# A change to a kernel

A Trainium2 kernel in raw Bass. Each change is traced through the code before it is run; then its result is given, and at the end why.

## The reference

~~~python
import numpy as np
import jax
import jax.numpy as jnp
def _softmax(x, axis=-1):
    return jax.nn.softmax(x, axis=axis)
def _gelu(x):
    return jax.nn.gelu(x, approximate=True)
def _silu(x):
    return jax.nn.silu(x)
def _sigmoid(x):
    return jax.nn.sigmoid(x)
def _layernorm(x, axis=-1, eps=1e-05):
    m = jnp.mean(x, axis=axis, keepdims=True)
    v = jnp.var(x, axis=axis, keepdims=True)
    return (x - m) / jnp.sqrt(v + eps)
def _scatter_add(tgt, idx, src, axis=0):
    return tgt.at[idx].add(src)
def _segment_sum(src, seg, n):
    return jax.ops.segment_sum(src, seg, n)
kernel_name = 'mk_rec_standalone_d1_rec_r8_f1486a'
def setup_inputs(seed: int=0):
    np.random.seed(seed)
    _w = jnp.asarray
    def _rec_inputs():
        import jax
        import jax.numpy as jnp
        _rk = jax.random.key(seed)
        r_feature = -0.0002422 + 0.999987 * jax.random.normal(jax.random.fold_in(_rk, 1), (2048, 200, 64), jnp.float32)
        return r_feature
    r_feature = _rec_inputs()
    def _L0_rec_setup():
        import jax, jax.numpy as jnp
        import numpy as np
        B, F, E = (256, 200, 64)
        key = jax.random.key(seed)
        k1, k2 = jax.random.split(key)
        feature = jax.random.normal(k1, (B, F, E), dtype=jnp.float32)
        weight = 0.01 * jax.random.normal(k2, (F, E, E), dtype=jnp.float32)
        return {'feature': feature, 'weight': weight}
    _L0_rec_all = _L0_rec_setup()
    _L0_rec_in = {k: v for k, v in _L0_rec_all.items() if k in ('weight',)}
    del _L0_rec_all
    return {'r_feature': r_feature, 'L0_rec_weight': _L0_rec_in['weight']}
def reference(r_feature, L0_rec_weight):
    import jax
    import jax.numpy as jnp
    def _L0_rec_ref(feature, weight):
        import jax, jax.numpy as jnp
        import numpy as np
        B, F, E = (256, 200, 64)
        bilinear = jnp.einsum('bie,ied->bid', feature, weight)
        out = jnp.einsum('bid,bjd->bij', bilinear, feature)
        return out
    y = _L0_rec_ref(r_feature, L0_rec_weight)
    return y
_drawn_inputs = setup_inputs
def setup_inputs(seed=0):
    import zlib
    import numpy as np
    out = dict(_drawn_inputs(seed))
    spreads = {}
    factors = {}
    for name, (base, spread) in spreads.items():
        noise = np.random.default_rng([zlib.crc32(name.encode()), seed]).standard_normal(out[name].shape)
        drawn = base * np.exp(spread * noise) if base else spread * noise
        out[name] = jnp.asarray(drawn.astype(out[name].dtype))
    for name, factor in factors.items():
        out[name] = (out[name] * factor).astype(out[name].dtype)
    return out
~~~

## The kernel

This version passes the check below.

~~~python
from contextlib import ExitStack
import concourse.bass as bass
from concourse import mybir
from concourse.alu_op_type import AluOpType as ALU
F32 = mybir.dt.float32
def feature_interaction(nc, feature, weight, out):
    B, F, E = feature.shape
    NB = 128
    BLOCKS = B // NB
    FH = F // 2
    C = 4
    R = 4
    LINES = FH // C
    GROUPS = [8] * (FH // 8) + [FH % 8]
    NG = len(GROUPS)
    QUADS = NB // R
    PB = 2
    SETS_B = NB // PB
    XSLOTS = 2
    TILES = 4
    OSLOTS = 12
    WSLOTS = 3
    REST = 4
    FA = FH // 16 * 16
    BUNDLES = [range(2 * v, 2 * v + 2) for v in range(NG // 2 - 1)] + [range(NG // 2 * 2 - 2, NG)]
    NV = len(BUNDLES)
    XPAIRS = max(sum(GROUPS[u] for u in bundle) for bundle in BUNDLES)
    assert 2 * E == 128 and B % NB == 0 and FH % 8 == C and R == 2 * PB
    assert PB * F <= 512 and OSLOTS % REST == 0 and SETS_B % REST == 0
    feature_v = feature.rearrange("b f e -> b (f e)")
    weight_v = weight.rearrange("(m h) e d -> h e m d", h=2)
    out_v = out.rearrange("b (m h) j -> m b (h j)", h=2)
    transposed_at = {3: 0, 10: 1, 19: 2, 29: 3, 40: 4, 50: 5}
    weighed_at = {10: 0, 19: 1, 29: 2, 40: 3, 50: 4, 59: 5}
    assert sorted(transposed_at.values()) == sorted(weighed_at.values()) == list(range(NV))
    assert all(s // 2 + WSLOTS - 1 >= min(2 * BUNDLES[v][-1] + 1, LINES - 1) for s, v in transposed_at.items())
    assert all(PB * (s + 1) >= min(8 * BUNDLES[v][-1] + 8, FH) for s, v in weighed_at.items())
    uses = []
    for u in BUNDLES[0]:
        uses.append(("transposes", u))
    for v in range(NV):
        if v + 1 < NV:
            uses += [("transposes", u) for u in BUNDLES[v + 1]]
        uses += [("bilinear", u) for u in BUNDLES[v]]
    for n in range(BLOCKS):
        for s in range(SETS_B):
            uses.append(("scores", n * SETS_B + s))
            if n + 1 < BLOCKS and s in transposed_at:
                uses += [("transposes", (n + 1) * NG + u) for u in BUNDLES[transposed_at[s]]]
            if n + 1 < BLOCKS and s in weighed_at:
                uses += [("bilinear", (n + 1) * NG + u) for u in BUNDLES[weighed_at[s]]]
    turn = {use: k for k, use in enumerate(uses)}
    ctx = ExitStack()
    with ctx:
        def sbuf(name, shape):
            return ctx.enter_context(nc.sbuf_tensor(name, shape, F32))
        def sem(name):
            return ctx.enter_context(nc.semaphore(name))
        w = sbuf("w", [128, FH, E])
        ident = sbuf("ident", [128, 128])
        x = sbuf("x", [128, XSLOTS, 2 * E * XPAIRS])
        xt = sbuf("xt", [128, QUADS, QUADS, C, R])
        bl = sbuf("bl", [128, NB, NB])
        win = sbuf("win", [128, WSLOTS, R, F + 1])
        staging = sbuf("staging", [FH, OSLOTS, PB, 2, F])
        ps = [ctx.enter_context(nc.psum_tensor(f"ps{q}", [128, 2, 512], F32)) for q in range(TILES)]
        w_loaded = [sem(f"w_loaded{i}") for i in range(NG)]
        x_loaded = [sem(f"x_loaded{i}") for i in range(XSLOTS)]
        ident_zero = sem("ident_zero")
        ident_ready = sem("ident_ready")
        transposed = sem("transposed")
        xt_stored = sem("xt_stored")
        bilinear_done = sem("bilinear_done")
        bl_stored = sem("bl_stored")
        own_filled = sem("own_filled")
        win_filled = sem("win_filled")
        scores_done = sem("scores_done")
        staged_act = sem("staged_act")
        staged_dve = sem("staged_dve")
        out_written = [sem(f"out_written{i}") for i in range(OSLOTS)]
        rest_written = [sem(f"rest_written{i}") for i in range(OSLOTS // REST)]
        block = ctx.enter_context(nc.Block())
        def tile_of(what, at):
            return ps[turn[what, at] % TILES]
        def transpose_tile(n, u):
            cells = tile_of("transposes", n * NG + u)[:].rearrange("p l (k c r) -> p l k c r", c=C, r=R)
            return cells[:, 0:GROUPS[u] // C]
        def bilinear_tile(n, u):
            return tile_of("bilinear", n * NG + u)
        def line_of_xt(n, t):
            return xt[:, t, :, :, :] if n % 2 == 0 else xt[:, :, t, :, :]
        def group_of_xt(n, u):
            lines = slice(2 * u, 2 * u + GROUPS[u] // C)
            if n % 2 == 0:
                return xt[:, lines].rearrange("p l k c r -> p k l (c r)")
            return xt[:, :, lines].rearrange("p k l c r -> p k l (c r)")
        def quad_of_xt(n, k):
            return xt[:, 0:LINES, k, :, :] if n % 2 == 0 else xt[:, k, 0:LINES, :, :]
        def group_of_bl(n, u):
            if n % 2 == 0:
                return bl[:, 8 * u:8 * u + GROUPS[u], :]
            return bl[:, :, 8 * u:8 * u + GROUPS[u]]
        def row_of_bl(n, b):
            return bl[:, b, 0:FH] if n % 2 else bl[:, 0:FH, b]
        def staged_by_dve(s):
            return s % 3 == 2
        def wait_staged(engine, s):
            by_dve = (s + 1) // 3
            if staged_by_dve(s):
                engine.wait_ge(staged_dve, by_dve)
            else:
                engine.wait_ge(staged_act, s + 1 - by_dve)
        def wait_tile(engine, what, at):
            k = turn[what, at] - TILES
            if k < 0:
                return
            before, then = uses[k]
            if before == "transposes":
                engine.wait_ge(xt_stored, then + 1)
            elif before == "bilinear":
                engine.wait_ge(bl_stored, then + 1)
            else:
                wait_staged(engine, then)
        @block.sync
        def _(sp):
            def load_x(at):
                n, v = at // NV, at % NV
                if at >= XSLOTS:
                    before = at - XSLOTS
                    sp.wait_ge(transposed, before // NV * NG + BUNDLES[before % NV][-1] + 1)
                first, size = 16 * E * BUNDLES[v][0], 2 * E * sum(GROUPS[u] for u in BUNDLES[v])
                sp.dma_start(x[:, at % XSLOTS, 0:size],
                             feature_v[n * NB:(n + 1) * NB, first:first + size]
                             ).then_inc(x_loaded[at % XSLOTS], 16)
            def load_w(u):
                ms = slice(8 * u, 8 * u + GROUPS[u])
                for h in range(2):
                    sp.dma_start(w[64 * h:64 * h + 64, ms, :], weight_v[h, :, ms, :]).then_inc(w_loaded[u], 16)
            def store(s):
                slot = s % OSLOTS
                wait_staged(sp, s)
                sp.dma_start(out_v[0:FA, PB * s:PB * (s + 1), :], staging[0:FA, slot]
                             ).then_inc(out_written[slot], 16)
            for v in range(NV + XSLOTS):
                load_x(v)
                if v < NV:
                    for u in BUNDLES[v]:
                        load_w(u)
            for n in range(BLOCKS):
                for s in range(SETS_B):
                    store(n * SETS_B + s)
                    if s - 2 in transposed_at:
                        at = (n + 1) * NV + transposed_at[s - 2] + XSLOTS
                        if at < BLOCKS * NV:
                            load_x(at)
            for slot in range(OSLOTS):
                uses = (BLOCKS * SETS_B - slot + OSLOTS - 1) // OSLOTS
                sp.wait_ge(out_written[slot], 16 * uses)
                if slot % REST == REST - 1:
                    sp.wait_ge(rest_written[slot // REST], 16 * uses)
        @block.gpsimd
        def _(pool):
            nc.gpsimd.memset(ident[:], 0.0).then_inc(ident_zero, 1)
            pool.wait_ge(ident_zero, 1)
            nc.gpsimd.affine_select(out=ident[:], in_=ident[:], compare_op=ALU.not_equal, fill=1.0,
                                    base=0, pattern=[[-1, 128]], channel_multiplier=1
                                    ).then_inc(ident_ready, 1)
            def store_rest(s):
                slot, first = s % OSLOTS, s - REST + 1
                for t in range(first, s + 1):
                    wait_staged(pool, t)
                nc.gpsimd.dma_start(out_v[FA:FH, PB * first:PB * (s + 1), :],
                                    staging[FA:FH, slot - REST + 1:slot + 1].rearrange("p s b h j -> p (s b) (h j)")
                                    ).then_inc(rest_written[slot // REST], 16)
            for s in range(REST - 1, BLOCKS * SETS_B, REST):
                store_rest(s)
        @block.tensor
        def _(pe):
            def transposes(n, u):
                v = min(u // 2, NV - 1)
                at = n * NV + v
                if u == BUNDLES[v][0]:
                    pe.wait_ge(x_loaded[at % XSLOTS], 16 * (at // XSLOTS + 1))
                wait_tile(pe, "transposes", n * NG + u)
                for c in range(GROUPS[u]):
                    m = 8 * (u - BUNDLES[v][0]) + c
                    last = nc.tensor.transpose(transpose_tile(n, u)[:, c // C, :, c % C, :],
                                               x[:, at % XSLOTS, 2 * E * m:2 * E * (m + 1)], ident[:])
                last.then_inc(transposed, 1)
            def bilinear(n, u):
                pe.wait_ge(xt_stored, n * NG + u + 1)
                if n == 0:
                    pe.wait_ge(w_loaded[u], 32)
                wait_tile(pe, "bilinear", n * NG + u)
                for c in range(GROUPS[u]):
                    m = 8 * u + c
                    for h in range(2):
                        last = nc.tensor.matmul(bilinear_tile(n, u)[64 * h:64 * h + 64, c // 4, NB * (c % 4):NB * (c % 4 + 1)],
                                                w[64 * h:64 * h + 64, m, :],
                                                line_of_xt(n, m // C)[64 * h:64 * h + 64, :, m % C, :],
                                                start=True, stop=True)
                last.then_inc(bilinear_done, 1)
            def scores(n, k, i):
                s = n * SETS_B + 2 * k + i
                if k == 0 and i == 0:
                    pe.wait_ge(bl_stored, (n + 1) * NG)
                if i == 0:
                    pe.wait_ge(win_filled, n * QUADS + k + 1)
                tile = tile_of("scores", s)
                wait_tile(pe, "scores", s)
                for b in range(PB):
                    for h in range(2):
                        last = nc.tensor.matmul(tile[0:FH, h, F * b:F * (b + 1)],
                                                row_of_bl(n, R * k + PB * i + b)[64 * h:64 * h + 64],
                                                win[64 * h:64 * h + 64, (n * QUADS + k) % WSLOTS, PB * i + b,
                                                    1 - h:1 - h + F],
                                                start=True, stop=True)
                last.then_inc(scores_done, 1)
            pe.wait_ge(ident_ready, 1)
            for u in BUNDLES[0]:
                transposes(0, u)
            for v in range(NV):
                if v + 1 < NV:
                    for u in BUNDLES[v + 1]:
                        transposes(0, u)
                for u in BUNDLES[v]:
                    bilinear(0, u)
            for n in range(BLOCKS):
                for s in range(SETS_B):
                    scores(n, s // 2, s % 2)
                    if n + 1 < BLOCKS and s in transposed_at:
                        for u in BUNDLES[transposed_at[s]]:
                            transposes(n + 1, u)
                    if n + 1 < BLOCKS and s in weighed_at:
                        for u in BUNDLES[weighed_at[s]]:
                            bilinear(n + 1, u)
        def stage(engine, copy, staged, s):
            slot = s % OSLOTS
            engine.wait_ge(scores_done, s + 1)
            used = s // OSLOTS
            if used:
                engine.wait_ge(out_written[slot], 16 * used)
                engine.wait_ge(rest_written[slot // REST], 16 * used)
            copy(staging[:, slot, :, :, :].rearrange("p b h j -> p h b j"),
                 tile_of("scores", s)[0:FH, :, 0:PB * F].rearrange("p h (b j) -> p h b j", j=F)
                 ).then_inc(staged, 1)
        @block.scalar
        def _(act):
            def store_xt(n, u):
                act.wait_ge(transposed, n * NG + u + 1)
                lines = GROUPS[u] // C
                if n:
                    act.wait_ge(bilinear_done, n * NG)
                    act.wait_ge(own_filled, (n - 1) * QUADS + 2 * u + lines)
                nc.scalar.copy(group_of_xt(n, u), transpose_tile(n, u).rearrange("p l k c r -> p k l (c r)")
                               ).then_inc(xt_stored, 1)
            def store_bl(n, u):
                act.wait_ge(bilinear_done, n * NG + u + 1)
                if n:
                    act.wait_ge(scores_done, (n - 1) * SETS_B + 4 * u + GROUPS[u] // 2)
                cells = "p (c b) -> p c b" if n % 2 == 0 else "p (c b) -> p b c"
                weighed = bilinear_tile(n, u)[:].rearrange("p a c -> p (a c)")[:, 0:NB * GROUPS[u]]
                nc.scalar.copy(group_of_bl(n, u), weighed.rearrange(cells, b=NB)).then_inc(bl_stored, 1)
            for u in BUNDLES[0]:
                store_xt(0, u)
            for v in range(NV):
                if v + 1 < NV:
                    for u in BUNDLES[v + 1]:
                        store_xt(0, u)
                for u in BUNDLES[v]:
                    store_bl(0, u)
            for n in range(BLOCKS):
                for s in range(SETS_B):
                    if not staged_by_dve(n * SETS_B + s):
                        stage(act, nc.scalar.copy, staged_act, n * SETS_B + s)
                    if n + 1 < BLOCKS and s in transposed_at:
                        for u in BUNDLES[transposed_at[s]]:
                            store_xt(n + 1, u)
                    if n + 1 < BLOCKS and s in weighed_at:
                        for u in BUNDLES[weighed_at[s]]:
                            store_bl(n + 1, u)
        @block.vector
        def _(dve):
            def fill_own(q):
                n, k = q // QUADS, q % QUADS
                if k == 0:
                    dve.wait_ge(xt_stored, (n + 1) * NG)
                if q >= WSLOTS:
                    dve.wait_ge(scores_done, 2 * (q - WSLOTS) + 2)
                nc.vector.tensor_copy(win[:, q % WSLOTS, :, 1:F + 1:2].rearrange("p r (g c) -> p r g c", c=C),
                                      quad_of_xt(n, k).rearrange("p g c r -> p r g c")
                                      ).then_inc(own_filled, 1)
            def fill_other(q):
                dve.wait_ge(own_filled, q + 1)
                slot = q % WSLOTS
                nc.vector.tensor_copy(win[64:128, slot, :, 0:F:2], win[0:64, slot, :, 1:F + 1:2])
                nc.vector.tensor_copy(win[0:64, slot, :, 2:F + 1:2], win[64:128, slot, :, 1:F + 1:2]
                                      ).then_inc(win_filled, 1)
            LAST = BLOCKS * QUADS
            for q in range(WSLOTS - 1):
                fill_own(q)
                if q:
                    fill_other(q - 1)
            for q in range(LAST):
                if q + WSLOTS - 1 < LAST:
                    fill_own(q + WSLOTS - 1)
                if q + WSLOTS - 2 < LAST:
                    fill_other(q + WSLOTS - 2)
                for s in (2 * q, 2 * q + 1):
                    if staged_by_dve(s):
                        stage(dve, nc.vector.tensor_copy, staged_dve, s)
def kernel(r_feature, L0_rec_weight):
    import numpy as np
    import concourse.bacc as bacc
    from concourse.bass_utils import run_bass_kernel_spmd
    nc = bacc.Bacc("TRN2", target_bir_lowering=False, num_devices=1, dynamic_dma_scratch_size=2048)
    feature = np.ascontiguousarray(r_feature)
    weight = np.ascontiguousarray(L0_rec_weight)
    B, F, _ = feature.shape
    feature_dram = nc.dram_tensor("feature_dram", feature.shape, F32, kind="ExternalInput").ap()
    weight_dram = nc.dram_tensor("weight_dram", weight.shape, F32, kind="ExternalInput").ap()
    out_dram = nc.dram_tensor("out_dram", (B, F, F), F32, kind="ExternalOutput").ap()
    feature_interaction(nc, feature_dram, weight_dram, out_dram)
    done = run_bass_kernel_spmd(nc, [{"feature_dram": feature, "weight_dram": weight}], core_ids=[0])
    return done.results[0]["out_dram"]
~~~

## The check

Each version is built for the chip and then run in the instruction-level simulator with its race detector on. The run must end, and the outputs must be finite and agree with the reference within bounds. A version can fail by a data race, a semaphore race, a deadlock, NaN or inf, wrong values, a read of memory that it has not written, or a refusal by the build. The simulator fills memory that was never written with NaN and refuses most reads of bytes that still belong to an earlier tile. The race detector takes semaphore waits and drains, with what follows from them, as order. Queue order serves between TensorE's matmuls and transposes, except in the row-tile case below; on another engine it does not order a compute instruction's write after an earlier compute instruction's read, whatever the distance. It also counts as data races, when nothing orders them, two engines on one PSUM bank and 32-partition quadrant, reads included; two matmuls from different row tiles of one tiling mode into one bank and quadrant; and two Pool instructions in which different Q7 cores both read or both write the same 16 partitions, the cores being counted from each operand's start partition. A wait on an engine's compute instruction covers its earlier compute instructions. Most reads of SBUF or PSUM bytes last written under another tensor's name are refused, padding included.

## Change 1, to the kernel above

~~~diff
--- before.py
+++ after.py
@@ -18,23 +18,24 @@
     SETS_B = NB // PB
     XSLOTS = 2
     TILES = 4
-    OSLOTS = 12
+    OSLOTS = 16
     WSLOTS = 3
-    REST = 4
     FA = FH // 16 * 16
-    BUNDLES = [range(2 * v, 2 * v + 2) for v in range(NG // 2 - 1)] + [range(NG // 2 * 2 - 2, NG)]
+    APART = 4
+    TOP = FA + APART * (FH - FA - 1) + 1
+    REST = 16 // PB
+    BUNDLES = [range(2 * v, min(2 * v + 2, NG)) for v in range((NG + 1) // 2)]
     NV = len(BUNDLES)
-    XPAIRS = max(sum(GROUPS[u] for u in bundle) for bundle in BUNDLES)
     assert 2 * E == 128 and B % NB == 0 and FH % 8 == C and R == 2 * PB
-    assert PB * F <= 512 and OSLOTS % REST == 0 and SETS_B % REST == 0
+    assert PB * F <= 512 and OSLOTS % REST == 0 and SETS_B % REST == 0 and TOP <= NB
     feature_v = feature.rearrange("b f e -> b (f e)")
     weight_v = weight.rearrange("(m h) e d -> h e m d", h=2)
     out_v = out.rearrange("b (m h) j -> m b (h j)", h=2)
-    transposed_at = {3: 0, 10: 1, 19: 2, 29: 3, 40: 4, 50: 5}
-    weighed_at = {10: 0, 19: 1, 29: 2, 40: 3, 50: 4, 59: 5}
+    transposed_at = {3: 0, 10: 1, 19: 2, 28: 3, 37: 4, 46: 5, 54: 6}
+    weighed_at = {10: 0, 19: 1, 28: 2, 37: 3, 46: 4, 54: 5, 59: 6}
     assert sorted(transposed_at.values()) == sorted(weighed_at.values()) == list(range(NV))
     assert all(s // 2 + WSLOTS - 1 >= min(2 * BUNDLES[v][-1] + 1, LINES - 1) for s, v in transposed_at.items())
-    assert all(PB * (s + 1) >= min(8 * BUNDLES[v][-1] + 8, FH) for s, v in weighed_at.items())
+    assert all(PB * (s + 1) >= (8 * BUNDLES[v][-1] + 8 if v + 1 < NV else TOP) for s, v in weighed_at.items())
     uses = []
     for u in BUNDLES[0]:
         uses.append(("transposes", u))
@@ -58,11 +59,11 @@
             return ctx.enter_context(nc.semaphore(name))
         w = sbuf("w", [128, FH, E])
         ident = sbuf("ident", [128, 128])
-        x = sbuf("x", [128, XSLOTS, 2 * E * XPAIRS])
+        x = sbuf("x", [128, XSLOTS, 16 * E])
         xt = sbuf("xt", [128, QUADS, QUADS, C, R])
         bl = sbuf("bl", [128, NB, NB])
         win = sbuf("win", [128, WSLOTS, R, F + 1])
-        staging = sbuf("staging", [FH, OSLOTS, PB, 2, F])
+        staging = sbuf("staging", [TOP, OSLOTS, PB, 2, F])
         ps = [ctx.enter_context(nc.psum_tensor(f"ps{q}", [128, 2, 512], F32)) for q in range(TILES)]
         w_loaded = [sem(f"w_loaded{i}") for i in range(NG)]
         x_loaded = [sem(f"x_loaded{i}") for i in range(XSLOTS)]
@@ -79,6 +80,7 @@
         staged_dve = sem("staged_dve")
         out_written = [sem(f"out_written{i}") for i in range(OSLOTS)]
         rest_written = [sem(f"rest_written{i}") for i in range(OSLOTS // REST)]
+        margin_zero = sem("margin_zero")
         block = ctx.enter_context(nc.Block())
         def tile_of(what, at):
             return ps[turn[what, at] % TILES]
@@ -97,11 +99,10 @@
         def quad_of_xt(n, k):
             return xt[:, 0:LINES, k, :, :] if n % 2 == 0 else xt[:, k, 0:LINES, :, :]
         def group_of_bl(n, u):
-            if n % 2 == 0:
-                return bl[:, 8 * u:8 * u + GROUPS[u], :]
-            return bl[:, :, 8 * u:8 * u + GROUPS[u]]
+            places = slice(8 * u, 8 * u + GROUPS[u]) if 8 * u < FA else slice(FA, TOP, APART)
+            return bl[:, places, :] if n % 2 == 0 else bl[:, :, places]
         def row_of_bl(n, b):
-            return bl[:, b, 0:FH] if n % 2 else bl[:, 0:FH, b]
+            return bl[:, b, 0:TOP] if n % 2 else bl[:, 0:TOP, b]
         def staged_by_dve(s):
             return s % 3 == 2
         def wait_staged(engine, s):
@@ -124,13 +125,12 @@
         @block.sync
         def _(sp):
             def load_x(at):
-                n, v = at // NV, at % NV
+                n, u = at // NG, at % NG
                 if at >= XSLOTS:
-                    before = at - XSLOTS
-                    sp.wait_ge(transposed, before // NV * NG + BUNDLES[before % NV][-1] + 1)
-                first, size = 16 * E * BUNDLES[v][0], 2 * E * sum(GROUPS[u] for u in BUNDLES[v])
+                    sp.wait_ge(transposed, at - XSLOTS + 1)
+                size = 2 * E * GROUPS[u]
                 sp.dma_start(x[:, at % XSLOTS, 0:size],
-                             feature_v[n * NB:(n + 1) * NB, first:first + size]
+                             feature_v[n * NB:(n + 1) * NB, 16 * E * u:16 * E * u + size]
                              ).then_inc(x_loaded[at % XSLOTS], 16)
             def load_w(u):
                 ms = slice(8 * u, 8 * u + GROUPS[u])
@@ -141,23 +141,32 @@
                 wait_staged(sp, s)
                 sp.dma_start(out_v[0:FA, PB * s:PB * (s + 1), :], staging[0:FA, slot]
                              ).then_inc(out_written[slot], 16)
-            for v in range(NV + XSLOTS):
-                load_x(v)
-                if v < NV:
-                    for u in BUNDLES[v]:
-                        load_w(u)
+            def store_rest(s):
+                first = s - REST + 1
+                half = slice(first % OSLOTS, first % OSLOTS + REST)
+                for i in range(FH - FA):
+                    p = FA + APART * i
+                    sp.dma_start(out_v[FA + i:FA + i + 1, PB * first:PB * (s + 1), :],
+                                 staging[p:p + 1, half].rearrange("p s b h j -> p (s b) (h j)")
+                                 ).then_inc(rest_written[first % OSLOTS // REST], 16)
+            for u in range(NG + XSLOTS):
+                load_x(u)
+                if u < NG:
+                    load_w(u)
             for n in range(BLOCKS):
                 for s in range(SETS_B):
                     store(n * SETS_B + s)
-                    if s - 2 in transposed_at:
-                        at = (n + 1) * NV + transposed_at[s - 2] + XSLOTS
-                        if at < BLOCKS * NV:
-                            load_x(at)
+                    if s % REST == REST - 1:
+                        store_rest(n * SETS_B + s)
+                    if n + 1 < BLOCKS and s - 2 in transposed_at:
+                        for u in BUNDLES[transposed_at[s - 2]]:
+                            if (n + 1) * NG + u + XSLOTS < BLOCKS * NG:
+                                load_x((n + 1) * NG + u + XSLOTS)
             for slot in range(OSLOTS):
                 uses = (BLOCKS * SETS_B - slot + OSLOTS - 1) // OSLOTS
                 sp.wait_ge(out_written[slot], 16 * uses)
                 if slot % REST == REST - 1:
-                    sp.wait_ge(rest_written[slot // REST], 16 * uses)
+                    sp.wait_ge(rest_written[slot // REST], 16 * (FH - FA) * uses)
         @block.gpsimd
         def _(pool):
             nc.gpsimd.memset(ident[:], 0.0).then_inc(ident_zero, 1)
@@ -165,27 +174,15 @@
             nc.gpsimd.affine_select(out=ident[:], in_=ident[:], compare_op=ALU.not_equal, fill=1.0,
                                     base=0, pattern=[[-1, 128]], channel_multiplier=1
                                     ).then_inc(ident_ready, 1)
-            def store_rest(s):
-                slot, first = s % OSLOTS, s - REST + 1
-                for t in range(first, s + 1):
-                    wait_staged(pool, t)
-                nc.gpsimd.dma_start(out_v[FA:FH, PB * first:PB * (s + 1), :],
-                                    staging[FA:FH, slot - REST + 1:slot + 1].rearrange("p s b h j -> p (s b) (h j)")
-                                    ).then_inc(rest_written[slot // REST], 16)
-            for s in range(REST - 1, BLOCKS * SETS_B, REST):
-                store_rest(s)
         @block.tensor
         def _(pe):
             def transposes(n, u):
-                v = min(u // 2, NV - 1)
-                at = n * NV + v
-                if u == BUNDLES[v][0]:
-                    pe.wait_ge(x_loaded[at % XSLOTS], 16 * (at // XSLOTS + 1))
-                wait_tile(pe, "transposes", n * NG + u)
+                at = n * NG + u
+                pe.wait_ge(x_loaded[at % XSLOTS], 16 * (at // XSLOTS + 1))
+                wait_tile(pe, "transposes", at)
                 for c in range(GROUPS[u]):
-                    m = 8 * (u - BUNDLES[v][0]) + c
                     last = nc.tensor.transpose(transpose_tile(n, u)[:, c // C, :, c % C, :],
-                                               x[:, at % XSLOTS, 2 * E * m:2 * E * (m + 1)], ident[:])
+                                               x[:, at % XSLOTS, 2 * E * c:2 * E * (c + 1)], ident[:])
                 last.then_inc(transposed, 1)
             def bilinear(n, u):
                 pe.wait_ge(xt_stored, n * NG + u + 1)
@@ -210,7 +207,7 @@
                 wait_tile(pe, "scores", s)
                 for b in range(PB):
                     for h in range(2):
-                        last = nc.tensor.matmul(tile[0:FH, h, F * b:F * (b + 1)],
+                        last = nc.tensor.matmul(tile[0:TOP, h, F * b:F * (b + 1)],
                                                 row_of_bl(n, R * k + PB * i + b)[64 * h:64 * h + 64],
                                                 win[64 * h:64 * h + 64, (n * QUADS + k) % WSLOTS, PB * i + b,
                                                     1 - h:1 - h + F],
@@ -240,9 +237,9 @@
             used = s // OSLOTS
             if used:
                 engine.wait_ge(out_written[slot], 16 * used)
-                engine.wait_ge(rest_written[slot // REST], 16 * used)
+                engine.wait_ge(rest_written[slot // REST], 16 * (FH - FA) * used)
             copy(staging[:, slot, :, :, :].rearrange("p b h j -> p h b j"),
-                 tile_of("scores", s)[0:FH, :, 0:PB * F].rearrange("p h (b j) -> p h b j", j=F)
+                 tile_of("scores", s)[0:TOP, :, 0:PB * F].rearrange("p h (b j) -> p h b j", j=F)
                  ).then_inc(staged, 1)
         @block.scalar
         def _(act):
@@ -261,6 +258,7 @@
                 cells = "p (c b) -> p c b" if n % 2 == 0 else "p (c b) -> p b c"
                 weighed = bilinear_tile(n, u)[:].rearrange("p a c -> p (a c)")[:, 0:NB * GROUPS[u]]
                 nc.scalar.copy(group_of_bl(n, u), weighed.rearrange(cells, b=NB)).then_inc(bl_stored, 1)
+            act.wait_ge(margin_zero, 2)
             for u in BUNDLES[0]:
                 store_xt(0, u)
             for v in range(NV):
@@ -296,6 +294,8 @@
                 nc.vector.tensor_copy(win[64:128, slot, :, 0:F:2], win[0:64, slot, :, 1:F + 1:2])
                 nc.vector.tensor_copy(win[0:64, slot, :, 2:F + 1:2], win[64:128, slot, :, 1:F + 1:2]
                                       ).then_inc(win_filled, 1)
+            nc.vector.memset(bl[:, FA:TOP, :], 0.0).then_inc(margin_zero, 1)
+            nc.vector.memset(bl[:, 0:FA, FA:TOP], 0.0).then_inc(margin_zero, 1)
             LAST = BLOCKS * QUADS
             for q in range(WSLOTS - 1):
                 fill_own(q)
~~~

### Trace

1. The diff, hunk by hunk.
   - Constants: `OSLOTS` 12→16, `REST` 4→8, new `APART = 4` and `TOP`, `BUNDLES` rebuilt, both schedule dicts and one assert changed.
   - `x` shrinks to `[128, 2, 1024]`. `staging` becomes `[TOP, 16, 2, 2, 200]`. Semaphore `margin_zero` is new.
   - `group_of_bl` spreads the last group over partitions-to-be FA, FA+4, and so on. `row_of_bl` reads `0:TOP`.
   - SP: `load_x` runs per group, and `store_rest` moves here from Pool as single-partition DMAs. The `rest_written` totals are multiplied by `FH - FA`.
   - Pool: its stores and their waits are removed.
   - PE: `transposes` waits per group, and the scores output is `tile[0:TOP]`.
   - `stage`: copies `0:TOP` and uses the new `rest_written` count.
   - ACT waits on `margin_zero`, and DVE issues two memsets of `bl`.

2. Numbers. F=200, FH=100, FA=96, so `TOP` = 96+4·3+1 = 109. NG=13 (twelve groups of 8, one of 4). `BUNDLES` has six pairs and `[12]`, so NV=7. BLOCKS=16, SETS_B=64, QUADS=32. Asserts: 16%8=0, 64%8=0, 109≤128. For the transposes, sets 3, 10, 19, 28, 37, 46, 54 give 3, 7, 11, 16, 20, 25, 29 against 3, 7, 11, 15, 19, 23, 24. For the weighing, 22, 40, 58, 76, 94, 110, 120 against 16, 32, 48, 64, 80, 96, 109. All hold.

3. Space per partition: w 25600, ident 512, x 8192, xt 65536, bl 65536, win 9648, staging 51200. The sum is 226224 bytes. The Trainium skill gives 224 KiB = 229376 active; less the requested 2048 of DMA scratch this is 227328. About 1.1 KB remains, and the passing code used 225712. It fits.

4. Do the per-group loads of `x` keep order? The prologue loads at=0..14. Load 14 waits `transposed >= 13`, which the block 0 transposes reach without it. At s=5 in block 0, the pair u=0,1 of block 1 triggers loads 15 and 16, which are groups 2 and 3 of block 1, needed after set 10. At s=56, u=12 triggers load 27, group 1 of block 2. Each load waits `transposed >= at - 1`, so the slot's previous reader is finished. PE waits 16·(at//2+1) on that slot, with one DMA per slot in flight. This is ordered and acyclic.

5. `store_rest` on SP. It issues no wait of its own; is set `first` staged? `store` runs `wait_staged(sp, s)` for every set in order before it, so all eight are covered. Four DMAs each add 16 to `rest_written[half]`, so a round adds 64. `stage` waits `16 * (FH - FA) * used` = 64 for used=1, a full total. The next round's DMAs cannot be issued before all eight slots are restaged, and each restage waited for that total. The final wait is 64·64 = 4096; the Trainium skill names no ceiling that this passes. The source partitions are 96, 100, 104, 108, whose outputs are lines 96..99 as placed by `slice(FA, TOP, APART)`. The 16-long outer dimension matches on both sides.

6. Is the last group's write into `bl` early? `store_bl` for u=12 waits only for `scores_done` 48+2=50 in the previous block, yet it now writes places up to 108, read by set 54. It also waits `bilinear_done` for a bilinear issued after set 59. A wait on a PE instruction covers the earlier ones, and MATMULs complete in program order by the Trainium skill. Sets 0..59, samples 0..119, are finished. Closed.

7. PSUM tiles. `uses` and the PE loops still walk the same dicts. After set 54 both list transposes(12), bilinear(10), bilinear(11), and ACT follows the same sequence. DVE reaches `fill_own` of the next block's quad 0 at q=30, after the last transposes at set 54 and their stores. PE needs only quads already filled for sets up to 59. No cycle appears. An output of 109 rows touches the same four quadrants as 100 did.

8. Memsets. DVE issues them first, each incrementing `margin_zero`, and ACT waits for 2 before any store. ACT's `bl` writes are therefore ordered after them, and PE follows through `bl_stored`. DVE waits for nothing beforehand, so there is no deadlock.

9. Who writes the places 97..99, 101..103, 105..107 that `row_of_bl` now reads? In block 0 the read is `bl[:, 0:109, b]`. `memset(bl[:, FA:TOP, :])` wrote dim1 96..108 for all 128 of dim2, and the groups wrote dim1 0..95. Every b is covered, so block 0 is clean.

10. Block 1 is odd, so the read is `bl[:, b, 0:109]` with b along dim1 from 0 to 127, and margin columns on dim2.
    - b = 0..95: `memset(bl[:, 0:FA, FA:TOP])` and then block 0's group stores over all dim2. Written.
    - b = 96..108: the first memset. Written.
    - b = 109..127: neither memset reaches dim1 ≥ 109. Block 0's stores are `bl[:, places, :]` with places at most 108. Block 1's stores are `bl[:, :, places]`, which write dim2 0..95, 96, 100, 104 and 108 in these rows and nothing between.
    
    So `bl[:, 109:128, {97..99, 101..103, 105..107}]` has no writer before block 1's scores.

11. Is it really read? Set 54 of block 1 has k=27, i=0; at b=1 the sample is 4·27+1 = 109. The matmul takes `bl[64*h:64*h+64, 109, 0:109]` as its stationary operand, including column 97. In the old code the slice ended at `0:FH` = 100 with all 100 places written densely, so the gap did not exist. The unwritten cells hold NaN. Each stationary column feeds only its own output row, so the NaN goes to PSUM rows 97..99 and similar, then to staging partitions that no DMA stores. DRAM would stay right, but the read itself is of bytes never written.

12. Could an earlier event hide it? Block 0 and sets 0..53 of block 1 touch only written cells, and the staging, rest and x paths closed above. The operands of the 109-row copies and matmuls start at partitions 0 or 64 and stay inside their tensors.

13. Weighing. One fault is found, and it is certain on every schedule: block 1, set 54, sample 109 reads margin cells of `bl` which neither memset nor any store covers. The forecast is a failure as a read of never-written memory; the same event could instead be reported as NaN on the way, since the matmul carries it into PSUM.

Verdict before the run: it reads memory that it has not written, or goes out of bounds (chance of passing: 4 in 100).

### Result

The version read memory that it had not written, or went out of bounds.

~~~text
RuntimeError: Attempt to read data for sbuf tensor bl (id: 10) accessed memory that's partially uninitialized
~~~

## Trying a fix

Step 10 found it: the message's tensor `bl` is partially uninitialized in its margin cells, `bl[:, TOP:NB, FA:TOP]` less the places 96, 100, 104 and 108. A third memset there, counted by ACT's wait, keeps the spread places and overlaps neither existing memset.

~~~diff
--- before.py
+++ after.py
@@ -259,5 +259,5 @@
                 weighed = bilinear_tile(n, u)[:].rearrange("p a c -> p (a c)")[:, 0:NB * GROUPS[u]]
                 nc.scalar.copy(group_of_bl(n, u), weighed.rearrange(cells, b=NB)).then_inc(bl_stored, 1)
-            act.wait_ge(margin_zero, 2)
+            act.wait_ge(margin_zero, 3)
             for u in BUNDLES[0]:
                 store_xt(0, u)
@@ -297,4 +297,5 @@
             nc.vector.memset(bl[:, FA:TOP, :], 0.0).then_inc(margin_zero, 1)
             nc.vector.memset(bl[:, 0:FA, FA:TOP], 0.0).then_inc(margin_zero, 1)
+            nc.vector.memset(bl[:, TOP:NB, FA:TOP], 0.0).then_inc(margin_zero, 1)
             LAST = BLOCKS * QUADS
             for q in range(WSLOTS - 1):
~~~

The three disjoint memsets cover every margin cell for rows 0 to 127, so odd blocks read only written bytes; even blocks were already covered. ACT's wait for 3 matches three increments, orders its stores after all memsets, and `bl_stored` carries that to PE. No space is added and DVE waits for nothing first. The remaining risk is a fault past block 1, set 54, hidden so far, perhaps in the single-partition stores; their counts of 64 per round agree. Chance of passing: 90 in 100.

The patched version passed the check.

The pass confirms that the third memset with `act.wait_ge(margin_zero, 3)` closes the unwritten cells, and the patch cures the fault for the check; it was not run on a chip. It also lets later blocks and the new single-partition stores run clean under the race detector. It gives up nothing of the change; ACT's first store merely waits for one more memset. No other place needs mending.

## Why change 1 failed

The rule comes from the check: a read of `bl` must not touch bytes never written, even where their products are thrown away. Before the change, `0:FH` read 100 densely written places in either orientation, so no gap needed a writer. A chip's stored results would not suffer: by `lhsT.T @ rhs`, each gap column feeds only its own output row, and `store_rest` reads only partitions 96, 100, 104 and 108.

On a chip. Only the checker objects to this; by the code and the pages no harm to the result on a chip follows (not run).

The trace in hindsight. The cause was reached. Step 10 decided it by splitting b into 0..95, 96..108 and 109..127; step 11 named the likely first reader and showed that DRAM stays right. Step 1 miscounts the asserts, since the diff changes two: it adds `TOP <= NB` to one and rewrites the bound over `weighed_at`. Recounted: 226224 bytes against 227328, 225712 for the old code, `TOP` 109, 64 per round and 4096 in all for `rest_written`, and `scores_done` 50 against the later bilinear after set 59. The step 13 doubt between an unwritten read and NaN is settled by the message. The patched version also bears out, in the simulator, the space, slot, load and `rest_written` steps, since the patch leaves those lines alone.

To carry over. When a kernel pads an operand with gaps and swaps the buffer's axes on alternate blocks, list, for each orientation, a writer ahead of the first read for every gap cell that is read, over the full index range, including rows beyond the padded extent.
